# A change to a kernel

A Trainium2 kernel in raw Bass. Each change is traced through the code before it is run; then its result is given, and at the end why.

## The inputs

From the reference program:

~~~python
kernel_name = 'mk_adaln_d1_jaxref_r8_e7a46e'
~~~

The reference program's inputs, by name, type and shape:

~~~text
L0_attn_x: float32 [4, 512, 256]
L0_attn_wq: float32 [2048, 256]
L0_attn_wk: float32 [2048, 256]
L0_attn_wv: float32 [2048, 256]
L0_attn_wo: float32 [256, 2048]
L0_attn_q_norm_w: float32 [128]
L0_attn_k_norm_w: float32 [128]
L0_attn_rope_cos: float32 [256, 64]
L0_attn_rope_sin: float32 [256, 64]
L0_ffn_gate_weight: float32 [64, 256]
L0_ffn_Wg: float32 [64, 176, 256]
L0_ffn_Wu: float32 [64, 176, 256]
L0_ffn_Wd: float32 [64, 256, 176]
L0_ffn_Sg: float32 [352, 256]
L0_ffn_Su: float32 [352, 256]
L0_ffn_Sd: float32 [256, 352]
L0_c: float32 [4, 256]
L0_wmod: float32 [256, 1536]
~~~

## The kernel

This version passes the check below. Parts that the changes do not touch are left out, as marked.

~~~python
from contextlib import ExitStack
import concourse.bass as bass
from concourse import mybir
F32 = mybir.dt.float32
I32 = mybir.dt.int32
U32 = mybir.dt.uint32
F32R = mybir.dt.float32r
ALU = mybir.AluOpType
ACT = mybir.ActivationFunctionType
X = mybir.AxisListType.X
P = 128
B, T, D = 4, 512, 256
TT = T // P
NT = B * TT
NTOK = B * T
KC = D // P
H, DH = 16, 128
CAP = 50.0
E, M = 64, 176
MC = 88
MS = 352
K, NG, GS, TG = 6, 8, 8, 3
C = 96
# ... lines 24 to 41 stand in the diff
SPREAD = {9: (0, 3), 10: (3, 4), 11: (7, 4), 12: (11, 1), 13: (12, 4), 14: (16, 4), 15: (20, 4)}
def build(nc, x, wqkv, wo, qkw, cossin, ct, wmod, gate, sgu, sd, wgu, wd, out):
    with ExitStack() as ctx:
        def sb(name, shape, dt=F32):
            return ctx.enter_context(nc.sbuf_tensor(name, shape, dt))
        def sem(name):
            return ctx.enter_context(nc.semaphore(name))
        ps = ctx.enter_context(nc.psum_tensor("ps", [P, 8, 512], F32))
        h2_d = nc.dram_tensor("h2_rows", (NTOK, D), F32, kind="Internal").ap()
        buf_d = nc.dram_tensor("slot_rows", (E * C, RW), F32, kind="Internal").ap()
# ... lines 52 to 58 stand in the diff
        modt = sb("modt", [P, 4, B])
        w95 = sb("w95", [P, NT, E])
        ident = sb("ident", [P, P])
        neghalf = sb("neghalf", [P, 8])
        gates = sb("gates", [P, KC, E])
        wge = sb("wge", [P, GEARLY, KC, 2 * M])
        wde = sb("wde", [MR, EARLY, 2, D])
        warena = sb("warena", [P, KC * H * 3 * DH])
        wq = warena[:].rearrange("p (k h c) -> p k h c", k=KC, h=H)
        wos = sb("wos", [P, H, D])
        arena2 = sb("arena2", [P, 8704])
        at = [0]
        def part(n):
# ... lines 72 to 86 stand in the diff
        lrow = sb("lrow", [E, RW])
        lidx = sb("lidx", [E, 1], I32)
        sq = part(TT * 2 * DH).rearrange("p (i c d) -> p i c d", i=TT, c=2)
        qn = part(TT * DH).rearrange("p (i d) -> p i d", i=TT)
        kr = part(TT * DH).rearrange("p (i d) -> p i d", i=TT)
        on = part(TT * DH).rearrange("p (i d) -> p i d", i=TT)
        ot = part(T)
        yacc = part(TT * D).rearrange("p (i d) -> p i d", i=TT)
# ... lines 95 to 97 left out
        rat = [at[0] - KC * 6 * D - 6 * D]
        def again(shape, dt=F32):
# ... lines 100 to 112 left out
        h2s = again([KC, T])
# ... lines 114 to 139 left out
        sc = sb("sc", [P, KC, B])
# ... lines 141 to 149 stand in the diff
        acts = warena[:, 2560:2560 + NACT * T].rearrange("p (m t) -> p m t", m=NACT)
        sg = warena[:, 5120:5120 + 2 * T].rearrange("p (a t) -> p a t", a=2)
        h2t = warena[:, half:half + B * KC * T].rearrange("p (b k t) -> p b k t", b=B, k=KC)
        sds = wos[:, 8:11, :]
        w95t = warena[0:E, 2 * NT * D:2 * NT * D + NTOK]
        o95 = vx[0:E, 0:D]
        lastf = vx[0:E, D:D + 1]
        o95g = pay[:].rearrange("p i d -> p (i d)")[0:E, 0:B * D].rearrange("p (b d) -> p b d", b=B)
# ... lines 158 to 186 stand in the diff
        trir = sb("trir", [P, P], F32R)
# ... lines 188 to 192 left out
        iotae = sb("iotae", [P, E])
# ... lines 194 to 209 stand in the diff
        ys = [sem(f"ys{a}") for a in range(NACC)]
        o95s = [sem(f"o95s{i}") for i in range(ORING)]
        acc_in = [sem(f"acc_in{b}") for b in range(B)]
        block = ctx.enter_context(nc.Block())
        sflat = ps[:, 4:7, :].rearrange("p a c -> p (a c)")
        yps = ps[:, 4:6, :].rearrange("p a (u d) -> p (a u) d", d=D)
        def cnt(b, n):
            return b * H + (n + 1)
        def head(n):
            return n % H if isinstance(n, int) else n
        def some(count):
            return not (isinstance(count, int) and count <= 0)
# ... lines 222 to 235 left out
        def _(sp):
# ... lines 237 to 243 left out
            sp.dma_start(css[:], cossin).then_inc(s["ld_small"], 16)
            sp.dma_start(wq[:, :, nf:H, :], wqkv[:, :, nf:H, :]).then_inc(s["ld_wqkv"], 16)
# ... lines 246 to 262 stand in the diff
            def rows_of(b):
                sp.dma_start(rcur[:].rearrange("p c d -> p (c d)"),
                             mod_d[b, 0:3, :].rearrange("c d -> (c d)").unsqueeze(0).to_broadcast([P, 3 * D])).then_inc(s["rows_in"], 16)
# ... lines 266 to 271 stand in the diff
                sp.dma_start(h2_rows[:, bass.ds(b, 1)].squeeze(1), pay[:, :, 0:D]).then_inc(s["h2_out"], 16)
# ... lines 273 to 280 left out
            sp.wait_ge(s["wl_rdy"], cnt(B - 1, 7))
# ... lines 282 to 333 stand in the diff
            for b in range(B):
                sp.wait_ge(s["cmb"], b + 1)
                sp.dma_start(out[b * T:(b + 1) * T].rearrange("(i p) d -> p i d", p=P), xs[:, b * TT:(b + 1) * TT, :]).then_inc(s["outd"], 16)
            sp.wait_ge(s["outd"], 16 * B)
# ... lines 338 to 345 stand in the diff
            pool.wait_ge(s["consts"], 3)
            pool.affine_select(out=ident[:], in_=ident[:], compare_op=ALU.not_equal, fill=1.0, base=0,
                               pattern=[[-1, P]], channel_multiplier=1).then_inc(s["consts"], 1)
# ... lines 349 to 355 stand in the diff
            pool.memset(lrow[:, D + 1:D + K], 0.0).then_inc(s["lrow_rdy"], 1)
            pool.iota(lrow[:, D + K:TOK], pattern=[[0, K]], base=0, channel_multiplier=1, allow_small_or_imprecise_dtypes=True).then_inc(s["lrow_rdy"], 1)
# ... lines 358 to 360 left out
            pool.iota(iota96[:], pattern=[[C, E]], base=0, channel_multiplier=0, allow_small_or_imprecise_dtypes=True).then_inc(s["consts"], 1)
            pool.iota(iotat[:], pattern=[[P, NT]], base=0, channel_multiplier=1, allow_small_or_imprecise_dtypes=True).then_inc(s["consts"], 1)
# ... lines 363 to 381 stand in the diff
                d = prob[:, OFF[3]:OFF[3] + P]
                pool.affine_select(out=d, in_=d, compare_op=ALU.is_ge, fill=0.0, base=0,
# ... lines 384 to 389 left out
            def period(b, p):
# ... lines 391 to 396 left out
                first, many = SPREAD[p] if static and p in SPREAD and has_before(b) else (0, 0)
# ... lines 398 to 401 left out
                    norms(b, p + 2)
# ... lines 403 to 416 stand in the diff
                for p in range(SIDE, H):
# ... lines 418 to 429 left out
            pool.indirect_dma_start(lrow[:, 0:D], None, h2_d, bass.IndirectOffsetOnAxis(ap=lidx[:, 0:1], axis=0),
                                    bounds_check=NTOK - 1, oob_is_err=False).then_inc(s["last_gat"], 16)
            for i in range(TT // 2, TT):
# ... lines 433 to 444 stand in the diff
            act_ = nc.scalar.activation
            a.wait_ge(s["ld_c"], 16)
# ... lines 447 to 471 left out
            def cap(b, n):
                for q, (j, w) in ((1, (0, 512)), (2, (1, 384)), (2, (3, 128)), (3, (2, 256))):
                    a.wait_ge(s["s_rdy"], 3 * cnt(b, n) + (q - 3))
                    act_(prob[:, OFF[j]:OFF[j] + w], sflat[:, OFF[j]:OFF[j] + w], ACT.Tanh,
                         scale=rn[:, bass.ds(head(n), 1), TT + j:TT + j + 1].squeeze(1)).then_inc(s["capped"], 1)
            def exps(b, n):
                a.wait_ge(s["capped"], 4 * cnt(b, n))
# ... lines 479 to 485 stand in the diff
                a.wait_ge(s["qt_ps"], cnt(b, n))
                act_(qth[:], ps[:, 2, :], ACT.Copy).then_inc(s["qth_rdy"], 1)
# ... lines 488 to 497 left out
            def period(b, p):
                static = isinstance(p, int)
                cap(b, p)
                if some(cnt(b, p - 1)):
# ... lines 502 to 507 stand in the diff
                if isinstance(p, int) and p == 4 and has_before(b):
# ... lines 509 to 538 left out
            def shared_silu(j):
                mw = MSC[j % 3][1]
                a.wait_ge(s["sg_ps"], j + 1)
# ... lines 542 to 547 stand in the diff
            shared_silu(2)
# ... lines 549 to 560 left out
            def e_orow(e, base):
                a.wait_ge(s["dn_ps"], base + e + 1)
# ... lines 563 to 602 stand in the diff
                v.wait_ge(s["aggr"], TT * (l + 1))
# ... lines 604 to 612 left out
            def h_low(b):
                for k in range(KC):
                    v.wait_ge(s["h_high"], KC * b + k + 1)
                    tt(htl[:, k, :], full[:, k, :], hth[:, k, :].bitcast(F32), ALU.subtract).then_inc(s["ht_rdy"], 1)
            def weights_low(b, n):
# ... lines 618 to 634 stand in the diff
            def h2_modulated(b):
                v.wait_ge(s["xn_rdy"], TT * (ln2(b) + 1))
# ... lines 637 to 643 stand in the diff
                ins.then_inc(s["hmod"], 2)
# ... lines 645 to 657 left out
            def qk_t(b, n):
                v.wait_ge(s["qth_rdy"], cnt(b, n))
                tt(qtl[:], ps[:, 2, :], qth[:].bitcast(F32), ALU.subtract).then_inc(s["qt_rdy"], 1)
# ... lines 661 to 673 stand in the diff
                nc.vector.reciprocal(rden[:, 0:3], o3[:, :, DH]).then_inc(s["den_rdy"], 1)
                nc.vector.reciprocal(rden[:, 3:4], ps[:, 6, 256 + DH:257 + DH]).then_inc(s["den_rdy"], 1)
# ... lines 676 to 689 left out
                    v.wait_ge(s["rt"], STEPS * b + rt[0])
# ... lines 691 to 702 stand in the diff
                rt[0] = 0
# ... lines 704 to 714 left out
            def route_experts(b):
                max8(b, w8, tmp, K)
# ... lines 717 to 723 stand in the diff
                step(b, tt(pay[:, :, D:D + K], w8[:, :, 0:K], e3(rs, K), ALU.mult), False)
                step(b, cp(pay[:, :, TOK].bitcast(I32), iotat[:, bass.ds(b * TT, TT)]), False)
# ... lines 726 to 758 left out
            def rows_clamped():
                v.wait_ge(s["clamp"], 3)
                ts(mrow[:, 0:4:3, :], mrow[:, 0:4:3, :], 0.25, None, ALU.max).then_inc(s["clamp"], 1)
                v.wait_ge(s["clamp"], 4)
# ... lines 763 to 770 stand in the diff
                    if p == 1:
# ... lines 772 to 844 left out
            for b in range(B - 1):
                for p in range(SIDE, H):
                    period(b, p)
                for p in range(SIDE):
                    period(b + 1, p)
# ... lines 850 to 870 stand in the diff
                    v.wait_ge(s["x_shared"], b)
                tt(shr[:, 2 * q:2 * q + 2, :], ps[:, 4 + q, :].rearrange("p (i d) -> p i d", i=2),
                   rgb[:, b:b + 1, :].to_broadcast([P, 2, D]), ALU.mult).then_inc(s["shr_rdy"], 1)
            def shared_res(b):
                v.wait_ge(s["shr_rdy"], 2 * b + 2)
                xb = xs[:, b * TT:(b + 1) * TT, :]
                tt(xb, xb, shr, ALU.add).then_inc(s["x_shared"], 1)
            def shared_add(b):
# ... lines 879 to 884 stand in the diff
            ln_stats(ln2(B - 1), B - 1)
# ... lines 886 to 917 left out
            shared_mul(10)
# ... lines 919 to 928 stand in the diff
                tt(act[:, e % 2], ps[0:C, 1 + e % 2, M:2 * M], gact[:, e % 2], ALU.mult).then_inc(s["act_rdy"], 1)
            def e_act_t(e, base):
                v.wait_ge(s["tr2_ps"], base + e + 1)
                cp(actt[:, e % 2], ps[0:MC, 3, 0:2 * C].rearrange("p (m c) -> p m c", m=2)).then_inc(s["actt_rdy"], 1)
            def e_period(e, base):
# ... lines 934 to 960 stand in the diff
            last_added(2)
# ... lines 962 to 966 left out
        def _(pe):
# ... lines 968 to 1004 left out
            def qk_t(b, n):
                pe.wait_ge(s["q_scaled"], cnt(b, n))
                pe.wait_ge(s["v_copied"], cnt(b, n))
                for i in range(TT):
                    last = pe.transpose(ps[:, 2, i * P:(i + 1) * P], qn[:, i, :], ident[:])
                last.then_inc(s["qt_ps"], 1)
                for i in range(TT):
                    last = pe.transpose(ps[:, 3, i * P:(i + 1) * P], kr[:, i, :], ident[:])
                last.then_inc(s["kt_ps"], 1)
# ... lines 1014 to 1022 stand in the diff
                        pe.wait_ge(s["rows_sb"], 1)
                    for m, (kp, qp) in enumerate(((kth, qth), (kth, qtl), (ktl, qth))):
                        last = mm(sflat[:, OFF[j]:OFF[j] + w], kp[:, j * P:(j + 1) * P], qp[:, T - w:T], start=(m == 0), stop=(m == 2))
                    if j != 1:
                        last.then_inc(s["s_rdy"], 1)
            def o_t(b, n):
                pe.wait_ge(s["o_normed"], 2 * cnt(b, n))
                for i in range(TT):
                    last = pe.transpose(ps[:, 7, i * P:(i + 1) * P], on[:, i, :], ident[:])
# ... lines 1032 to 1040 stand in the diff
                    pe.wait_ge(s["ot_rdy"], cnt(b, n - 1))
# ... lines 1042 to 1124 left out
            for b in range(B - 1):
                for p in range(SIDE, H):
                    period(b, p)
                for p in range(SIDE):
                    period(b + 1, p)
# ... lines 1130 to 1136 stand in the diff
                if b > 0:
                    pe.wait_ge(s["shr_rdy"], 2 * b)
                for q in qs:
                    for i in range(2 * q, 2 * q + 2):
                        for m, (m0, mw) in enumerate(MSC):
                            last = mm(ps[:, 4 + q, (i % 2) * D:(i % 2 + 1) * D], acts[0:mw, (3 * b + m) % NACT, i * P:(i + 1) * P], sds[0:mw, m, :],
                                      start=(m == 0), stop=(m == 2))
# ... lines 1144 to 1150 stand in the diff
            router(B - 1)
# ... lines 1152 to 1167 left out
            shared_up(11)
# ... lines 1169 to 1175 stand in the diff
                last.then_inc(s["tr1_ps"], 1)
# ... lines 1177 to 1219 left out
def kernel(**inputs):
# ... lines 1221 to 1247 left out
    for name, v in arrays.items():
        feed[f"in_{name}"] = c(v)
        args.append(nc.dram_tensor(f"in_{name}", v.shape, F32, kind="ExternalInput").ap())
    args.append(nc.dram_tensor("out_0", (NTOK, D), F32, kind="ExternalOutput").ap())
# ... lines 1252 to 1254 left out
~~~

## The check

Each version is built for the chip and then run in the instruction-level simulator with its race detector on. The run must end, and the outputs must be finite and agree with the reference within bounds. A version can fail by a data race, a semaphore race, a deadlock, NaN or inf, wrong values, a read of memory that it has not written, or a refusal by the build. The simulator fills memory that was never written with NaN and refuses most reads of bytes that still belong to an earlier tile.

## Change 1, to the kernel above

~~~diff
--- before.py
+++ after.py
@@ -24,18 +24,21 @@
 MSC = [(0, 128), (128, 128), (256, 96)]
 OFF = [0, 512, 1024, 896]
 PW = 1536
-GEARLY = 7
+GEARLY = 5
 EARLY = 4
-RING = 13
-ORING = 4
+RING = 18
+CUTS = ((40, 4), (52, 3), (64, 2))
+ORING = 5
 XR = 8
+TR = 16
+LEAD = 6
 MR = 96
 AHEAD = 7
 SIDE = 12
 STEPS = 61
 TOK = D + 2 * K
 RW = TOK + 1
-NACC = 2
+NACC = 4
 NACT = 5
 SKIP = 8192.0
 NOTOK = 4096
@@ -52,7 +55,6 @@
         h2t_d = nc.dram_tensor("h2_transposed", (B, P, KC * T), F32, kind="Internal").ap()
         acc_d = [nc.dram_tensor(f"acc{a}", (NTOK, D), F32, kind="Internal").ap() for a in range(NACC)]
         mod_d = nc.dram_tensor("mod_rows", (B, 4, D), F32, kind="Internal").ap()
-        o95_d = nc.dram_tensor("last_rows", (E, D), F32, kind="Internal").ap()
         xs = sb("xs", [P, NT, D])
         rcur = sb("rcur", [P, 3, D])
         rgb = sb("rgb", [P, B, D])
@@ -72,15 +74,9 @@
             v = arena2[:, at[0]:at[0] + n]
             at[0] += n
             return v
-        hth = sb("hth", [P, KC, T], F32R)
-        htl = sb("htl", [P, KC, T], F32R)
-        wh = sb("wh", [P, KC, 3 * DH], F32R)
-        wl = sb("wl", [P, KC, 3 * DH], F32R)
         xn = sb("xn", [P, TT, D])
-        qth = sb("qth", [P, T], F32R)
-        qtl = sb("qtl", [P, T], F32R)
-        kth = sb("kth", [P, T], F32R)
-        ktl = sb("ktl", [P, T], F32R)
+        woh = sb("woh", [P, D], F32R)
+        wol = sb("wol", [P, D], F32R)
         prob = sb("prob", [P, PW])
         vx = sb("vx", [P, 4 * TT * (DH + 1)])
         pay = sb("pay", [P, TT, RW])
@@ -141,9 +137,7 @@
         bst = sb("bst", [P, TT, 6])
         mv = sb("mv", [P, TT, 2])
         rstd = sb("rstd", [P, TT])
-        holdp = sb("holdp", [P, 5])
         warm = sb("warm", [P, 1])
-        holdv = sb("holdv", [P, 8])
         half = H * 3 * DH
         sgus = warena[:, 0:KC * 2 * MS].rearrange("p (k u m) -> p k u m", k=KC, u=2)
         shr = warena[:, 1536:1536 + TT * D].rearrange("p (i d) -> p i d", i=TT)
@@ -158,29 +152,18 @@
         xg = arena2[:, 0:XR * RW].rearrange("p (u d) -> p u d", u=XR)
         xgt = h2s.rearrange("p k t -> p (k t)")[:, 0:2 * KC * C].rearrange("p (u k c) -> p u k c", u=2, k=KC)
         gact = h2s.rearrange("p k t -> p (k t)")[0:C, 2 * KC * C:2 * KC * C + 2 * M].rearrange("p (u m) -> p u m", u=2)
-        wcol = h2s.rearrange("p k t -> p (k t)")[0:C, 2 * KC * C + 2 * M:2 * KC * C + 2 * M + XR * (2 + K)].rearrange("p (u c) -> p u c", u=XR)
+        wcol = h2s.rearrange("p k t -> p (k t)")[0:C, 2 * KC * C + 2 * M:2 * KC * C + 2 * M + TR * (2 + K)].rearrange("p (u c) -> p u c", u=TR)
+        tokc = h2s.rearrange("p k t -> p (k t)")[0:C, 2 * KC * C + 2 * M + TR * (2 + K):2 * KC * C + 2 * M + TR * (3 + K)].bitcast(I32)
         xnf = xn[:].rearrange("p i d -> p (i d)")
         act = xnf[0:C, 0:2 * M].rearrange("p (u m) -> p u m", u=2)
         actt = xnf[0:MC, 512:512 + 4 * C].rearrange("p (u m c) -> p u m c", u=2, m=2)
-        orow = wos[0:C, 0:ORING, :]
+        orow = [wos[0:C, c, :] for c in (0, 1, 2, 3, 15)]
         late = XR * RW
-        def gu_place(v):
-            return v.rearrange("p (k m) -> p k m", k=KC)
-        def wd_place(v):
-            return v.rearrange("p (m d) -> p m d", m=2)
-        GW, DW, tail = 2 * KC * M, 2 * D, half + 4096
-        wgus = [wge[:, u] for u in range(GEARLY)]
-        wgus += [gu_place(prob[:, u * GW:(u + 1) * GW]) for u in range(2)]
-        wgus += [gu_place(arena2[:, late + u * GW:late + (u + 1) * GW]) for u in range(2)]
-        wgus += [gu_place(warena[:, tail + u * GW:tail + (u + 1) * GW]) for u in range(2)]
-        wds = [wde[:, u] for u in range(EARLY)]
-        wds += [wd_place(vx[0:MR, (u + 1) * DW:(u + 2) * DW]) for u in range(3)]
-        wds += [wos[0:MR, c:c + 2, :] for c in (4, 6, 11, 13)]
-        wds += [wd_place(arena2[0:MR, late + 2 * GW:late + 2 * GW + DW]), wd_place(warena[0:MR, tail + 2 * GW:tail + 2 * GW + DW])]
-        assert late + 2 * GW + DW <= 4096 and len(wgus) == RING and len(wds) == RING
-        accs = [warena[:, a * NT * D:(a + 1) * NT * D].rearrange("p (i d) -> p i d", i=NT) for a in range(NACC)]
+        accs = [warena[:, NT * D:2 * NT * D].rearrange("p (i d) -> p i d", i=NT), wos[:],
+                warena[:, 0:NT * D].rearrange("p (i d) -> p i d", i=NT)]
+        accs.append(accs[0])
         def acc_of(e):
-            return e % NACC
+            return e % next(n for cut, n in CUTS if e < cut)
         def adds(a, e):
             return 16 * sum(acc_of(n) == a for n in range(e))
         tri = sb("tri", [P, P])
@@ -194,16 +177,50 @@
         iota96 = sb("iota96", [P, E])
         iotat = sb("iotat", [P, NT], I32)
         iotat1 = sb("iotat1", [P, NT])
-        zrow = sb("zrow", [P, D])
-        names = """ld_x0 ld_wq0 ld_x ld_c ld_wmod ld_wmod2 ld_small ld_wqkv ld_wo ld_gate ld_sh consts fills zeros tables
+        heads = ctx.enter_context(ExitStack())
+        def hb(name, shape):
+            return heads.enter_context(nc.sbuf_tensor(name, shape, F32R))
+        hth = hb("hth", [P, KC, T])
+        htl = hb("htl", [P, KC, T])
+        wh = hb("wh", [P, KC, 3 * DH])
+        wl = hb("wl", [P, KC, 3 * DH])
+        qth = hb("qth", [P, T])
+        qtl = hb("qtl", [P, T])
+        kth = hb("kth", [P, T])
+        ktl = hb("ktl", [P, T])
+        oth = hb("oth", [P, T])
+        otl = hb("otl", [P, T])
+        heads.close()
+        late_gu = [sb("late_h", [P, KC * T]), sb("late_l", [P, KC * T]), sb("late_wh", [P, KC * 3 * DH]), sb("late_wl", [P, KC * 3 * DH])]
+        late_wd = [sb(f"late_t{i}", [P, T]) for i in range(6)]
+        def gu_place(v):
+            return v.rearrange("p (k m) -> p k m", k=KC)
+        def wd_place(v):
+            return v.rearrange("p (m d) -> p m d", m=2)
+        GW, DW, tail = 2 * KC * M, 2 * D, half + 4096
+        wgus = [wge[:, u] for u in range(GEARLY)]
+        wgus += [gu_place(arena2[:, rat[0] + u * GW:rat[0] + (u + 1) * GW]) for u in range(2)]
+        wgus += [gu_place(m[:, 0:GW]) for m in late_gu]
+        wgus += [gu_place(warena[:, tail + u * GW:tail + (u + 1) * GW]) for u in range(2)]
+        wgus += [gu_place(prob[:, u * GW:(u + 1) * GW]) for u in range(2)]
+        wgus += [gu_place(arena2[:, late + u * GW:late + (u + 1) * GW]) for u in range(2)]
+        wgus += [gu_place(rcur[:].rearrange("p c d -> p (c d)")[:, 0:GW])]
+        wds = [wde[:, u] for u in range(EARLY)]
+        wds += [wos[0:MR, c:c + 2, :] for c in (4, 6, 11, 13)]
+        wds += [wd_place(m[0:MR, :]) for m in late_wd[0:4]]
+        wds += [wd_place(vx[0:MR, (u + 1) * DW:(u + 2) * DW]) for u in range(3)]
+        wds += [wd_place(m[0:MR, :]) for m in late_wd[4:6]]
+        wds += [wd_place(arena2[0:MR, late + 2 * GW:late + 2 * GW + DW])]
+        assert late + 2 * GW + DW <= 4096 and rat[0] + 2 * GW <= 8704 and len(wgus) == RING and len(wds) == RING
+        names = """ld_x0 ld_wq0 ld_x ld_c ld_wmod ld_wmod2 ld_small ld_wqkv ld_wo ld_gate ld_sh consts fills tables
             silu_c modt_ps rows_ps modt_sb rows_sb clamp mrow_rdy mrow_out rows_in g_rdy
             wh_rdy wl_rdy h_full h_high stats aggr var_eps rstd_rdy xn_rdy hmod xt_ps ht_rdy h2t_out h2_out logit_ps
             qkv_rdy squared k_copied v_copied ss_rdy r_tmp r_rdy q_scaled qt_ps kt_ps qth_rdy kth_rdy qt_rdy kt_rdy
-            s_rdy sum_inv probs pos_w capped expd p_rdy o_rdy den_rdy o_normed ot_ps ot_rdy y_rdy y_added h2s_rdy x2_rdy
+            s_rdy sum_inv probs pos_w capped expd p_rdy o_rdy den_rdy o_normed ot_ps oth_rdy ot_rdy woh_rdy wol_rdy y_rdy y_added h2s_rdy x2_rdy
             ones_rdy lrow_rdy rt soft rt_exp sel_rdy pos_rdy lastp_rdy lastt_ps slot_rdy tabw tab_free last_in lastp_upd carry pos_used last_gat
             last_out w95_ps w95_sb ld_sh3 ld_sd sg_ps sg_act sa_rdy sdn_ps shr_rdy
             tr1_ps xgt_rdy gu_ps gact_rdy act_rdy tr2_ps actt_rdy dn_ps orow_rdy
-            wcol_rdy x_shared o95_ld o95_g cmb_ps cmb cmb2 outd""".split()
+            wcol_rdy x_shared o95_g cmb_ps cmb cmb2 outd""".split()
         s = {n: sem(n) for n in names}
         xg_in = [sem(f"xg_in{i}") for i in range(XR)]
         w_in = [sem(f"w_in{i}") for i in range(RING)]
@@ -246,17 +263,20 @@
             sp.dma_start(xs[:, TT:NT, :], xr[:, TT:NT, :]).then_inc(s["ld_x"], 16)
             sp.dma_start(wos[:], wo).then_inc(s["ld_wo"], 16)
             sp.dma_start(gates[:], gate).then_inc(s["ld_gate"], 16)
-            for u in range(GEARLY):
-                sp.dma_start(wgus[u], wgu[u]).then_inc(w_in[u], 16)
-            for u in range(EARLY):
-                sp.dma_start(wds[u], wd[u]).then_inc(w_in[u], 16)
+            def gate_ups(us):
+                for u in us:
+                    sp.dma_start(wgus[u], wgu[u]).then_inc(w_in[u], 16)
+            def downs(us):
+                for u in us:
+                    sp.dma_start(wds[u], wd[u]).then_inc(w_in[u], 16)
+            gate_ups(range(GEARLY))
+            downs(range(EARLY))
             sp.wait_ge(s["fills"], 2)
             sp.dma_start(buf_d.rearrange("(a p) c -> p a c", p=P),
                          pay[:, 0, :].unsqueeze(1).to_broadcast([P, E * C // P, RW])).then_inc(s["tables"], 16)
-            sp.wait_ge(s["zeros"], 1)
             for a in range(NACC):
                 sp.dma_start(acc_d[a].rearrange("(i p) d -> p i d", p=P),
-                             zrow[:].unsqueeze(1).to_broadcast([P, NT, D])).then_inc(s["tables"], 16)
+                             pay[:, 0, 0:D].unsqueeze(1).to_broadcast([P, NT, D])).then_inc(s["tables"], 16)
             sp.wait_ge(s["mrow_rdy"], 1)
             sp.dma_start(mod_d, mrow).then_inc(s["mrow_out"], 16)
             sp.wait_ge(s["mrow_out"], 16)
@@ -266,6 +286,7 @@
             rows_of(0)
             sp.dma_start(rgb[:], mod_d[:, 3, :].unsqueeze(0).to_broadcast([P, B, D])).then_inc(s["rows_in"], 16)
             h2_rows = h2_d.rearrange("(b i p) d -> p b i d", b=B, p=P)
+            gate_ups(range(5, 7))
             sp.sem_inc(s["tab_free"], 1)
             def batch_out(b):
                 sp.wait_ge(s["hmod"], 2 * b + 2)
@@ -282,52 +303,65 @@
             sp.wait_ge(s["h2t_out"], 16 * (B - 1))
             sp.dma_start(sgus, sgu).then_inc(s["ld_sh"], 16)
             sp.dma_start(h2t[:, 0:B - 1].rearrange("p b k t -> p b (k t)"), h2t_d[0:B - 1].rearrange("b p n -> p b n")).then_inc(s["ld_sh"], 16)
-            sp.wait_ge(s["y_rdy"], cnt(B - 1, 11))
+            sp.wait_ge(s["y_rdy"], 2 * cnt(B - 1, 11))
             sp.dma_start(sds[:, 0:2, :], sd[0:2 * P, :].rearrange("(m p) d -> p m d", p=P)).then_inc(s["ld_sd"], 16)
             sp.dma_start(sds[0:MS - 2 * P, 2, :], sd[2 * P:MS, :]).then_inc(s["ld_sd"], 16)
+            sp.wait_ge(s["qkv_rdy"], B * H)
+            gate_ups(range(7, 13))
+            sp.wait_ge(s["wol_rdy"], cnt(B - 1, H - 2))
+            downs(range(4, 8))
+            sp.wait_ge(s["s_rdy"], 3 * B * H)
+            downs(range(8, 12))
+            sp.wait_ge(s["o_rdy"], B * H)
+            gate_ups(range(13, 15))
+            downs(range(12, 15))
             sp.wait_ge(s["tabw"], 16 * TT * K * (B - 1))
             sp.sem_inc(s["tab_free"], 1)
+            sp.wait_ge(s["y_rdy"], 2 * B * H)
+            downs(range(15, 17))
+            sp.wait_ge(s["x2_rdy"], 2 * B + 1)
+            gate_ups(range(15, 17))
+            downs(range(17, 18))
             sp.wait_ge(s["hmod"], 2 * B)
             sp.dma_start(h2_rows[:, B - 1], pay[:, :, 0:D]).then_inc(s["h2_out"], 16)
             sp.wait_ge(s["h2s_rdy"], B)
             sp.dma_start(h2t_d[B - 1], h2s.rearrange("p k t -> p (k t)")).then_inc(s["h2t_out"], 16)
             sp.wait_ge(s["h2t_out"], 16 * B)
             sp.dma_start(h2t[:, B - 1].rearrange("p k t -> p (k t)"), h2t_d[B - 1]).then_inc(s["ld_sh3"], 16)
-            sp.wait_ge(s["o_rdy"], B * H)
-            sp.wait_ge(s["y_rdy"], B * H)
-            sp.wait_ge(s["x2_rdy"], 2 * B + 1)
-            for u in range(EARLY, RING):
-                if u >= GEARLY:
-                    sp.dma_start(wgus[u], wgu[u]).then_inc(w_in[u], 16)
-                sp.dma_start(wds[u], wd[u]).then_inc(w_in[u], 16)
+            gate_ups(range(17, 18))
             sp.wait_ge(s["last_gat"], 16)
             sp.wait_ge(s["tables"], 16 * (1 + NACC))
+            for e in range(XR):
+                sp.dma_start(xg[C - 1:C, e, :], lrow[e:e + 1, :]).then_inc(xg_in[e], 16)
             sp.wait_ge(s["tabw"], 16 * NT * K)
-            sp.dma_start(buf_d.rearrange("(e s) c -> e s c", e=E)[:, C - 1, :], lrow[:]).then_inc(s["last_out"], 16)
-            sp.wait_ge(s["last_out"], 16)
             for e in range(XR):
-                sp.dma_start(xg[0:C, e, :], buf_d[e * C:(e + 1) * C, :]).then_inc(xg_in[e], 16)
+                sp.dma_start(xg[0:C - 1, e, :], buf_d[e * C:(e + 1) * C - 1, :]).then_inc(xg_in[e], 16)
+                if e == 0:
+                    sp.dma_start(buf_d.rearrange("(e s) c -> e s c", e=E)[XR:E, C - 1, :], lrow[XR:E, :]).then_inc(s["last_out"], 16)
             def gate_up(e):
                 sp.wait_ge(s["gu_ps"], e + 1)
                 sp.dma_start(wgus[e % RING], wgu[e + RING]).then_inc(w_in[e % RING], 16)
             def down(e):
                 sp.wait_ge(s["dn_ps"], e + 1)
                 sp.dma_start(wds[e % RING], wd[e + RING]).then_inc(w_in[e % RING], 16)
-            def last_row(e):
-                sp.wait_ge(s["orow_rdy"], e + 1)
-                sp.dma_start(o95_d[e:e + 1], orow[C - 1:C, e % ORING, :]).then_inc(o95s[e % ORING], 16)
+            def more_sum(a):
+                sp.wait_ge(ys[a], adds(a, E))
+                for b in range(B):
+                    sp.dma_start(accs[a][:, b * TT:(b + 1) * TT], acc_d[a][b * T:(b + 1) * T].rearrange("(i p) d -> p i d", p=P)).then_inc(acc_in[b], 16)
             for e in range(E + 2):
                 if e + RING < E:
                     gate_up(e)
                 if e >= 2:
                     if e - 2 + RING < E:
                         down(e - 2)
-                    last_row(e - 2)
-            for u in range(ORING):
-                sp.wait_ge(o95s[u], 16 * (E // ORING))
-            sp.dma_start(o95, o95_d).then_inc(s["o95_ld"], 16)
+                if e == 44:
+                    more_sum(3)
+                if e == 55:
+                    more_sum(2)
             for a in range(2):
                 sp.wait_ge(ys[a], adds(a, E))
+            for u in range(ORING):
+                sp.wait_ge(o95s[u], 16 * len(range(u, E, ORING)))
             for b in range(B):
                 for a in range(2):
                     sp.dma_start(accs[a][:, b * TT:(b + 1) * TT], acc_d[a][b * T:(b + 1) * T].rearrange("(i p) d -> p i d", p=P)).then_inc(acc_in[b], 16)
@@ -338,8 +372,6 @@
             sp.wait_ge(s["h2_out"], 16 * B)
         @block.gpsimd
         def _(pool):
-            def hold(c):
-                pool.tensor_tensor(holdp[:, c:c + 1], neghalf[:, 0:1], neghalf[:, 0:1], ALU.mult)
             pool.memset(ident[:], 0.0).then_inc(s["consts"], 1)
             pool.memset(tri[:], 1.0).then_inc(s["consts"], 1)
             pool.memset(neghalf[:], -0.5).then_inc(s["consts"], 1)
@@ -349,7 +381,6 @@
             pool.affine_select(out=tri[:], in_=tri[:], compare_op=ALU.is_gt, fill=0.0, base=0,
                                pattern=[[1, P]], channel_multiplier=-1).then_inc(s["consts"], 1)
             pool.memset(vx[:], 1.0).then_inc(s["ones_rdy"], 1)
-            pool.memset(zrow[:], 0.0).then_inc(s["zeros"], 1)
             pool.memset(pay[:, :, 0:TOK], 0.0).then_inc(s["fills"], 1)
             pool.memset(pay[:, :, TOK:RW].bitcast(I32), NOTOK).then_inc(s["fills"], 1)
             pool.memset(lrow[:, D:D + 1], 1.0).then_inc(s["lrow_rdy"], 1)
@@ -363,19 +394,16 @@
             pool.iota(iotat1[:], pattern=[[P, NT]], base=1, channel_multiplier=1, allow_small_or_imprecise_dtypes=True).then_inc(s["consts"], 1)
             def ln_rstd(l):
                 pool.wait_ge(s["aggr"], TT * (l + 1))
-                hold(3)
                 pool.tensor_scalar(rstd[:], mv[:, :, 1], 1e-5, None, ALU.add).then_inc(s["var_eps"], 1)
                 pool.wait_ge(s["var_eps"], l + 1)
                 pool.tensor_tensor(rstd[:], rstd[:], neghalf[:, 0:TT], ALU.pow).then_inc(s["rstd_rdy"], 1)
             def norms(b, n):
                 pool.wait_ge(s["ss_rdy"], cnt(b, n))
-                hold(2)
                 pool.tensor_scalar(rtmp[:], ss[:], 1.0 / DH, 1e-6, ALU.mult, ALU.add).then_inc(s["r_tmp"], 1)
                 pool.wait_ge(s["r_tmp"], cnt(b, n))
                 pool.tensor_tensor(rn[:, bass.ds(head(n), 1), :].squeeze(1), rtmp[:], neghalf[:], ALU.pow).then_inc(s["r_rdy"], 1)
             def mask(b, n):
                 pool.wait_ge(s["expd"], cnt(b, n))
-                hold(0 if not isinstance(n, int) or n % 2 else 4)
                 d = prob[:].rearrange("p (a c) -> p a c", a=3)[:, :, 0:P]
                 pool.affine_select(out=d, in_=d, compare_op=ALU.is_ge, fill=0.0, base=0,
                                    pattern=[[0, 3], [1, P]], channel_multiplier=-1).then_inc(s["p_rdy"], 1)
@@ -403,14 +431,13 @@
                 if many:
                     if p < SIDE:
                         pool.wait_ge(s["slot_rdy"], TT * b if p == SIDE - 1 else TT * (b - 1) + (first + min(many, 3) - 1) // K + 1)
-                        hold(1)
                     table(ik[first:first + min(many, 3)])
             ln_rstd(0)
             norms(0, 0)
             norms(0, 1)
             for p in range(2):
                 period(0, p)
-            with pool.Fori(2, SIDE) as p:
+            for p in range(2, SIDE):
                 period(0, p)
             pool.wait_ge(s["tables"], 16 * (1 + NACC))
             for b in range(B - 1):
@@ -433,12 +460,12 @@
                 pool.wait_ge(s["slot_rdy"], TT * (B - 1) + i + 1)
                 table(ik[i * K:(i + 1) * K])
             for e in range(E):
-                pool.wait_ge(xg_in[e % XR], 16 * (e // XR + 1))
+                pool.wait_ge(s["wcol_rdy"], 2 * e + 2)
                 pool.wait_ge(s["orow_rdy"], e + 1)
                 if e >= NACC:
                     pool.wait_ge(ys[acc_of(e)], adds(acc_of(e), e))
-                pool.indirect_dma_start(acc_d[acc_of(e)], bass.IndirectOffsetOnAxis(ap=xg[0:C, e % XR, TOK:TOK + 1].bitcast(I32), axis=0),
-                                        orow[0:C, e % ORING, :], None, bounds_check=NTOK - 1, oob_is_err=False,
+                pool.indirect_dma_start(acc_d[acc_of(e)], bass.IndirectOffsetOnAxis(ap=tokc[:, e % TR:e % TR + 1], axis=0),
+                                        orow[e % ORING], None, bounds_check=NTOK - 1, oob_is_err=False,
                                         compute_op=ALU.add).then_inc(ys[acc_of(e)], 16)
         @block.scalar
         def _(a):
@@ -479,7 +506,11 @@
                 act_(prob[:, 0:1280], prob[:, 0:1280], ACT.Exp, scale=CAP).then_inc(s["expd"], 1)
             def out_t(b, n):
                 a.wait_ge(s["ot_ps"], cnt(b, n))
-                act_(ot, ps[:, 7, :], ACT.Copy).then_inc(s["ot_rdy"], 1)
+                act_(oth[:], ps[:, 7, :], ACT.Copy).then_inc(s["oth_rdy"], 1)
+            def wo_high(b, n):
+                if some(cnt(b, n - 1)):
+                    a.wait_ge(s["y_rdy"], 2 * cnt(b, n - 1))
+                act_(woh[:], wos[:, bass.ds(head(n), 1), :].squeeze(1), ACT.Copy).then_inc(s["woh_rdy"], 1)
             def qk_high(b, n):
                 if some(cnt(b, n - 1)):
                     a.wait_ge(s["s_rdy"], 3 * cnt(b, n - 1))
@@ -502,6 +533,8 @@
                     out_t(b, p - 1)
                 if not (is_last(b) and static and p == H - 1):
                     qk_high(b, p + 1)
+                if some(cnt(b, p - 1)):
+                    wo_high(b, p - 1)
                 exps(b, p)
                 if isinstance(p, int) and p == 3 and has_before(b):
                     h2_static(b - 1)
@@ -542,6 +575,7 @@
                 if j >= 2:
                     a.wait_ge(s["sa_rdy"], j - 1)
                 act_(sg[0:mw, j % 2, :], ps[0:mw, 2 * (j % 2), :], ACT.Silu).then_inc(s["sg_act"], 1)
+            wo_high(B - 1, H - 1)
             shared_silu(0)
             shared_silu(1)
             out_t(B - 1, H - 1)
@@ -563,40 +597,46 @@
                 if e >= ORING:
                     a.wait_ge(ys[acc_of(e - ORING)], adds(acc_of(e - ORING), e - ORING + 1))
                     a.wait_ge(o95s[e % ORING], 16 * (e // ORING))
-                a.wait_ge(s["wcol_rdy"], base + e + 1)
-                act_(orow[:, e % ORING, :], ps[0:C, 4 + e % 2, 0:D], ACT.Copy,
-                     scale=wcol[:, e % XR, 0:1]).then_inc(s["orow_rdy"], 1)
-            def e_rows(e, base):
-                n = e + XR - ORING
-                a.wait_ge(ys[acc_of(e - ORING)], adds(acc_of(e - ORING), e - ORING + 1))
-                a.dma_start(xg[0:C, n % XR, :], buf_d[bass.ds((base + n) * C, C), :]).then_inc(xg_in[n % XR], 16)
+                a.wait_ge(s["wcol_rdy"], 2 * e + 2)
+                act_(orow[e % ORING], ps[0:C, 4 + e % 2, 0:D], ACT.Copy,
+                     scale=wcol[:, e % TR, 0:1]).then_inc(s["orow_rdy"], 1)
+            def e_last_row(e):
+                a.wait_ge(s["orow_rdy"], e + 1)
+                a.dma_start(o95[e:e + 1, :], orow[e % ORING][C - 1:C, :]).then_inc(o95s[e % ORING], 16)
+            def e_rows(n):
+                if n == XR:
+                    a.wait_ge(s["last_out"], 16)
+                a.wait_ge(s["wcol_rdy"], 2 * (n - XR) + 2)
+                a.dma_start(xg[0:C, n % XR, :], buf_d[n * C:(n + 1) * C, :]).then_inc(xg_in[n % XR], 16)
             def e_period(e, base):
                 if e == 0 and isinstance(base, int):
                     e_xgt(0, 0)
                 if not (isinstance(base, int) and base + e + 1 >= E):
                     e_xgt(e + 1, base)
                 e_silu(e, base)
+                if e >= 3:
+                    e_last_row(e - 3)
                 if not (isinstance(base, int) and base + e < 2):
                     e_orow(e - 2, base) if e >= 2 or isinstance(base, int) else e_orow(e - 2 + XR, base - XR)
-                if ORING <= e < E - (XR - ORING):
-                    e_rows(e, base)
+                if XR <= e + LEAD < E:
+                    e_rows(e + LEAD)
             for e in range(E):
                 e_period(e, 0)
+            e_last_row(E - 3)
             e_orow(E - 2, 0)
+            e_last_row(E - 2)
             e_orow(E - 1, 0)
+            e_last_row(E - 1)
             for q in range(4):
                 a.wait_ge(s["w95_ps"], q + 1)
                 act_(w95t[:, q * T:(q + 1) * T], ps[0:E, (6 + q) % 8, :], ACT.Copy).then_inc(s["w95_sb"], 1)
         @block.vector
         def _(v):
             tt, ts, cp = nc.vector.tensor_tensor, nc.vector.tensor_scalar, nc.vector.tensor_copy
-            def hold(c):
-                nc.vector.memset(holdv[:, c:c + 1], 0.0)
             def ln_stats(l, b):
                 for i in range(TT):
                     nc.vector.bn_stats(bst[:, i, :], xs[:, bass.ds(b * TT + i, 1), :].squeeze(1)).then_inc(s["stats"], 1)
                 v.wait_ge(s["stats"], TT * (l + 1))
-                hold(1)
                 for i in range(TT):
                     nc.vector.bn_aggr(mv[:, i, :], bst[:, i, :]).then_inc(s["aggr"], 1)
             def ln_norm(l, b):
@@ -618,17 +658,15 @@
                 v.wait_ge(s["wh_rdy"], cnt(b, n))
                 tt(wl[:], wq[:, :, bass.ds(head(n), 1), :].squeeze(2), wh[:].bitcast(F32), ALU.subtract).then_inc(s["wl_rdy"], 1)
             def x_attended(b):
-                v.wait_ge(s["y_added"], cnt(b, H - 1))
+                v.wait_ge(s["y_added"], 2 * cnt(b, H - 1))
                 v.wait_ge(s["rows_in"], 16 * (b + 2))
                 tt(yacc, yacc, rcur[:, 0:1, :].to_broadcast([P, TT, D]), ALU.mult).then_inc(s["x2_rdy"], 1)
                 v.wait_ge(s["x2_rdy"], 2 * b + 1)
                 xb = xs[:, bass.ds(b * TT, TT), :]
                 tt(xb, xb, yacc, ALU.add).then_inc(s["x2_rdy"], 1)
                 v.wait_ge(s["x2_rdy"], 2 * b + 2)
-                hold(0)
             def h2_scaled(b):
                 v.wait_ge(s["aggr"], TT * (ln2(b) + 1))
-                hold(6)
                 for i in range(TT):
                     nc.vector.scalar_tensor_tensor(out=xn[:, i, :], in0=xs[:, bass.ds(b * TT + i, 1), :].squeeze(1), scalar=mv[:, i, 0:1],
                                                    in1=rcur[:, 2, :], op0=ALU.subtract, op1=ALU.mult).then_inc(s["xn_rdy"], 1)
@@ -637,7 +675,6 @@
                 v.wait_ge(s["rstd_rdy"], ln2(b) + 1)
                 v.wait_ge(s["tables"], 16 * (1 + NACC))
                 v.wait_ge(s["tab_free"], b + 1)
-                hold(7)
                 for i in range(TT):
                     ins = nc.vector.scalar_tensor_tensor(out=pay[:, i, 0:D], in0=xn[:, i, :], scalar=rstd[:, i:i + 1],
                                                          in1=rcur[:, 1, :], op0=ALU.mult, op1=ALU.add)
@@ -661,13 +698,21 @@
                 v.wait_ge(s["kth_rdy"], cnt(b, n))
                 nc.vector.scalar_tensor_tensor(out=ktl[:], in0=ps[:, 3, :], scalar=g[:, bass.ds(head(n), 1)], in1=kth[:].bitcast(F32),
                                                op0=ALU.mult, op1=ALU.subtract).then_inc(s["kt_rdy"], 1)
+            def out_low(b, n):
+                v.wait_ge(s["oth_rdy"], cnt(b, n))
+                tt(otl[:], ps[:, 7, :], oth[:].bitcast(F32), ALU.subtract).then_inc(s["ot_rdy"], 1)
+            def wo_low(b, n):
+                v.wait_ge(s["woh_rdy"], cnt(b, n))
+                tt(wol[:], wos[:, bass.ds(head(n), 1), :].squeeze(1), woh[:].bitcast(F32), ALU.subtract).then_inc(s["wol_rdy"], 1)
             def y_add(b, n):
-                v.wait_ge(s["y_rdy"], cnt(b, n))
-                if isinstance(n, int) and n == 0:
-                    cp(yacc, yps).then_inc(s["y_added"], 1)
-                    return
-                v.wait_ge(s["y_added"], cnt(b, n - 1))
-                tt(yacc, yps, yacc, ALU.add).then_inc(s["y_added"], 1)
+                for q in range(2):
+                    ya, yp = yacc[:, 2 * q:2 * q + 2, :], yps[:, 2 * q:2 * q + 2, :]
+                    v.wait_ge(s["y_rdy"], 2 * cnt(b, n) + (q - 1))
+                    if isinstance(n, int) and n == 0:
+                        cp(ya, yp).then_inc(s["y_added"], 1)
+                    else:
+                        v.wait_ge(s["y_added"], 2 * cnt(b, n - 1) + (q - 1))
+                        tt(ya, yp, ya, ALU.add).then_inc(s["y_added"], 1)
             def o_norm(b, n):
                 v.wait_ge(s["o_rdy"], cnt(b, n))
                 o3 = ps[:, 7, 0:3 * (DH + 1)].rearrange("p (i d) -> p i d", i=3)
@@ -691,12 +736,10 @@
             def e3(ap, n):
                 return ap.unsqueeze(2).to_broadcast([P, TT, n])
             def max8(b, v8, src, keep):
-                hold(2)
                 for i in range(TT):
                     step(b, nc.vector.max(v8[:, i, :], src[:, i, :]), i == TT - 1)
                 step(b, nc.vector.memset(v8[:, :, keep:8], -1.0))
             def taken(b, c, out, v8, src):
-                hold(c)
                 for i in range(TT):
                     step(b, nc.vector.match_replace(out[:, i, :], v8[:, i, :], src[:, i, :], -1.0), i == TT - 1)
             def route_soft(b):
@@ -717,7 +760,6 @@
                 taken(b, 5, left, w8, tmp)
                 ts(selr[:], left, 0.0, None, ALU.is_lt).then_inc(s["sel_rdy"], 1)
             def route_counts(b):
-                hold(3)
                 for i in range(TT):
                     step(b, nc.vector.max_index(ei[:, i, :], w8[:, i, :], tmp[:, i, :]), i == TT - 1)
                 step(b, cp(pay[:, :, D + K:TOK], ei[:, :, 0:K]))
@@ -763,8 +805,12 @@
                 nc.vector.scalar_tensor_tensor(out=mrow[:, 0:4:3, :], in0=sign, scalar=-1.0, in1=mrow[:, 0:4:3, :],
                                                op0=ALU.add, op1=ALU.mult).then_inc(s["mrow_rdy"], 1)
             def period(b, p):
+                if some(cnt(b, p - 1)):
+                    out_low(b, p - 1)
                 if not (is_last(b) and isinstance(p, int) and p == H - 1):
                     qk_t(b, p + 1)
+                if some(cnt(b, p - 1)):
+                    wo_low(b, p - 1)
                 if not has_before(b) and isinstance(p, int) and p < 2:
                     rows_signed() if p == 0 else rows_clamped()
                 if isinstance(p, int) and has_before(b):
@@ -850,21 +896,20 @@
             for p in range(SIDE, H):
                 period(B - 1, p)
             def x_most(b):
-                v.wait_ge(s["y_added"], cnt(b, H - 2))
+                v.wait_ge(s["y_added"], 2 * cnt(b, H - 2))
                 xb = xs[:, b * TT:(b + 1) * TT, :]
                 v.wait_ge(s["rows_in"], 16 * (b + 2))
                 tt(yacc, yacc, rcur[:, 0:1, :].to_broadcast([P, TT, D]), ALU.mult).then_inc(s["x2_rdy"], 1)
                 v.wait_ge(s["x2_rdy"], 2 * b + 1)
                 tt(xb, xb, yacc, ALU.add).then_inc(s["x2_rdy"], 1)
             def x_last(b):
-                v.wait_ge(s["y_rdy"], cnt(b, H - 1))
+                v.wait_ge(s["y_rdy"], 2 * cnt(b, H - 1))
                 v.wait_ge(s["x2_rdy"], 2 * b + 2)
                 xb = xs[:, b * TT:(b + 1) * TT, :]
-                tt(yacc, yps, rcur[:, 0:1, :].to_broadcast([P, TT, D]), ALU.mult).then_inc(s["y_added"], 1)
-                v.wait_ge(s["y_added"], cnt(b, H - 1))
+                tt(yacc, yps, rcur[:, 0:1, :].to_broadcast([P, TT, D]), ALU.mult).then_inc(s["y_added"], 2)
+                v.wait_ge(s["y_added"], 2 * cnt(b, H - 1))
                 tt(xb, xb, yacc, ALU.add).then_inc(s["x2_rdy"], 1)
                 v.wait_ge(s["x2_rdy"], 2 * b + 3)
-                hold(0)
             def shared_half(b, q):
                 v.wait_ge(s["sdn_ps"], 2 * b + (q + 1))
                 if b > 0:
@@ -879,6 +924,8 @@
                 shared_half(b, 0)
                 shared_half(b, 1)
                 shared_res(b)
+            wo_low(B - 1, H - 1)
+            out_low(B - 1, H - 1)
             x_most(B - 1)
             shared_mul(1)
             x_last(B - 1)
@@ -919,10 +966,11 @@
             shared_mul(11)
             shared_add(3)
             def e_weight(e):
-                v.wait_ge(xg_in[e % XR], 16 * (e // XR + 1))
-                nc.vector.scalar_tensor_tensor(out=wcol[:, e % XR, 2:2 + K], in0=xg[0:C, e % XR, D + K:TOK], scalar=float(e),
+                v.wait_ge(xg_in[e % XR], 16 * (e // XR + 2))
+                cp(tokc[:, e % TR:e % TR + 1], xg[0:C, e % XR, TOK:TOK + 1].bitcast(I32)).then_inc(s["wcol_rdy"], 1)
+                nc.vector.scalar_tensor_tensor(out=wcol[:, e % TR, 2:2 + K], in0=xg[0:C, e % XR, D + K:TOK], scalar=float(e),
                                                in1=xg[0:C, e % XR, D:D + K], op0=ALU.is_equal, op1=ALU.mult,
-                                               accum_out=wcol[:, e % XR, 0:1]).then_inc(s["wcol_rdy"], 1)
+                                               accum_out=wcol[:, e % TR, 0:1]).then_inc(s["wcol_rdy"], 1)
             def e_mul(e, base):
                 v.wait_ge(s["gact_rdy"], base + e + 1)
                 v.wait_ge(s["gu_ps"], base + e + 1)
@@ -934,27 +982,45 @@
                 e_mul(e, base)
                 if not (isinstance(base, int) and base + e < 1):
                     e_act_t(e - 1, base)
+            def more_scaled(a, b):
+                sl = slice(b * TT, (b + 1) * TT)
+                v.wait_ge(acc_in[b], 16 * (4 - a))
+                tt(accs[a][:, sl], accs[a][:, sl], rgb[:, b:b + 1, :].to_broadcast([P, TT, D]), ALU.mult).then_inc(s["cmb2"], 1)
+            def more_added(a, b):
+                sl = slice(b * TT, (b + 1) * TT)
+                if b == 0:
+                    v.wait_ge(s["x_shared"], B * (4 - a))
+                v.wait_ge(s["cmb2"], B * (3 - a) + b + 1)
+                tt(xs[:, sl], xs[:, sl], accs[a][:, sl], ALU.add).then_inc(s["x_shared"], 1)
             def last_added(b):
                 sl = slice(b * TT, (b + 1) * TT)
                 v.wait_ge(s["cmb_ps"], b + 1)
-                if b == 0:
-                    v.wait_ge(s["x_shared"], B)
+                v.wait_ge(s["x_shared"], 2 * B + b + 1)
                 tt(xs[:, sl], xs[:, sl], ps[:, 2 * b:2 * b + 2, :].rearrange("p a (u d) -> p (a u) d", d=D), ALU.add).then_inc(s["x_shared"], 1)
             def sums_added(b):
                 sl = slice(b * TT, (b + 1) * TT)
-                v.wait_ge(acc_in[b], 32)
+                v.wait_ge(acc_in[b], 64)
                 tt(accs[0][:, sl], accs[0][:, sl], accs[1][:, sl], ALU.add).then_inc(s["cmb2"], 1)
-                v.wait_ge(s["cmb2"], 2 * b + 1)
+                v.wait_ge(s["cmb2"], 2 * B + 2 * b + 1)
                 tt(accs[0][:, sl], accs[0][:, sl], rgb[:, b:b + 1, :].to_broadcast([P, TT, D]), ALU.mult).then_inc(s["cmb2"], 1)
-                v.wait_ge(s["cmb2"], 2 * b + 2)
-                v.wait_ge(s["x_shared"], B + b + 1)
+                v.wait_ge(s["cmb2"], 2 * B + 2 * b + 2)
+                v.wait_ge(s["x_shared"], 3 * B + b + 1)
                 tt(xs[:, sl], xs[:, sl], accs[0][:, sl], ALU.add).then_inc(s["cmb"], 1)
+            e_weight(0)
             for e in range(E):
                 e_period(e, 0)
-                e_weight(e)
+                if e + 1 < E:
+                    e_weight(e + 1)
+                for a, first, many in ((3, 47, 8), (2, E - 6, 6)):
+                    if first <= e < first + many:
+                        n = e - first
+                        more_added(a, n // 2) if n % 2 else more_scaled(a, n // 2)
             e_act_t(E - 1, 0)
-            v.wait_ge(s["o95_ld"], 16)
+            for u in range(ORING):
+                v.wait_ge(o95s[u], 16 * len(range(u, E, ORING)))
             tt(o95g, o95.unsqueeze(1).to_broadcast([E, B, D]), rgb[0:E], ALU.mult).then_inc(s["o95_g"], 1)
+            more_scaled(2, 3)
+            more_added(2, 3)
             last_added(0)
             last_added(1)
             sums_added(0)
@@ -1014,9 +1080,9 @@
             def scores(b, n):
                 pe.wait_ge(s["qt_rdy"], cnt(b, n))
                 pe.wait_ge(s["kt_rdy"], cnt(b, n))
-                if some(cnt(b, n - 2)):
-                    pe.wait_ge(s["y_added"], cnt(b, n - 2))
                 for j, w in ((0, 512), (1, 384), (3, 128), (2, 256)):
+                    if j < 2 and some(cnt(b, n - 2)):
+                        pe.wait_ge(s["y_added"], 2 * cnt(b, n - 2) + (j - 1))
                     if j == 2 and some(cnt(b, n - 1)):
                         pe.wait_ge(s["o_normed"], 2 * cnt(b, n - 1))
                     elif j == 2:
@@ -1032,9 +1098,12 @@
                 last.then_inc(s["ot_ps"], 1)
             def proj(b, n):
                 pe.wait_ge(s["ot_rdy"], cnt(b, n))
-                for i in range(TT):
-                    last = mm(yps[:, i, :], ot[:, i * P:(i + 1) * P], wos[:, bass.ds(head(n), 1), :].squeeze(1), start=True, stop=True)
-                last.then_inc(s["y_rdy"], 1)
+                pe.wait_ge(s["wol_rdy"], cnt(b, n))
+                for i in range(TT):
+                    for m, (op, wp) in enumerate(((oth, woh), (oth, wol), (otl, woh))):
+                        last = mm(yps[:, i, :], op[:, i * P:(i + 1) * P], wp[:], start=(m == 0), stop=(m == 2))
+                    if i % 2:
+                        last.then_inc(s["y_rdy"], 1)
             def pv(b, n):
                 pe.wait_ge(s["p_rdy"], 2 * cnt(b, n))
                 if some(cnt(b, n - 1)):
@@ -1130,7 +1199,7 @@
             for p in range(SIDE, H):
                 period(B - 1, p)
             o_t(B - 1, H - 1)
-            pe.wait_ge(s["y_added"], cnt(B - 1, H - 2))
+            pe.wait_ge(s["y_added"], 2 * cnt(B - 1, H - 2))
             proj(B - 1, H - 1)
             def shared_down(b, qs=(0, 1)):
                 pe.wait_ge(s["sa_rdy"], b * 3 + 3)
@@ -1144,7 +1213,7 @@
                     last.then_inc(s["sdn_ps"], 1)
             shared_up(2)
             shared_up(3)
-            pe.wait_ge(s["y_added"], cnt(B - 1, H - 1))
+            pe.wait_ge(s["y_added"], 2 * cnt(B - 1, H - 1))
             h2_t(B - 1)
             pe.wait_ge(s["ld_sd"], 32)
             shared_down(0, (0,))
@@ -1169,7 +1238,7 @@
             shared_down(3)
             pe.wait_ge(s["shr_rdy"], 2 * B)
             def tr1(e):
-                pe.wait_ge(xg_in[e % XR], 16 * (e // XR + 1))
+                pe.wait_ge(xg_in[e % XR], 16 * (e // XR + 2))
                 pe.wait_ge(s["xgt_rdy"], e)
                 for k in range(KC):
                     last = pe.transpose(ps[:, 0, k * C:(k + 1) * C], xg[0:C, e % XR, k * P:(k + 1) * P], ident[0:C, 0:C])
~~~

### Trace

1. Diff order, effects only.
- Constants: GEARLY 5, RING 18, ORING 5, NACC 4, new CUTS, TR, LEAD.
- `o95_d` and `zrow` go. The fp32r head buffers move into `heads`, closed and reused as `late_gu`/`late_wd`. New `woh`, `wol`, `oth`, `otl`.
- `wcol`/`tokc` are rings of TR in `h2s`. `orow` is a list of `wos` rows; `accs` has four entries, `accs[3]` being `accs[0]`.
- SP: staged weight loads, `lrow` straight into `xg`, `more_sum(3)` and `more_sum(2)` inside the expert loop.
- Pool: dummy `hold` operations removed, Fori unrolled, scatter offsets from `tokc`.
- ACT: `wo_high`, `out_t` to `oth`, `e_last_row`, `e_rows(n)`.
- DVE: `out_low`, `wo_low`, halved `y_add`, `more_scaled`, `more_added`.
- PE: three-term `proj`, `y_rdy` and `y_added` counted twice per head.

2. Do the reused head bytes get overwritten early? `late_h` to `late_wl` have 1024, 1024, 768, 768 words, the same as hth, htl, wh, wl. Their loads follow `sp.wait_ge(s["qkv_rdy"], B * H)`. `late_t0..3` follow `s_rdy` 3*B*H, after the last scores. `late_t4`, `late_t5` (oth, otl) follow `y_rdy` 2*B*H. Each load follows the last reader's increment.

3. Other weight places. wos rows 4 to 7 and 11 to 14 load after `wol_rdy` of head 14. prob and vx load after `o_rdy` B*H. The arena tail ends at 2152+1408+512 = 4072, inside the yacc range, and waits `x2_rdy` 2B+1, which only `x_last` reaches. rcur (704 of 768 words) waits `hmod` 2B. Slots 5 and 6 start at `rat[0]`; the lines that fill that region are left out.

4. Zeros for `acc_d`: `pay[:, 0, 0:D]` is zeroed under `fills`, which SP waits for. DVE overwrites pay only after `s["tables"], 16 * (1 + NACC)` = 80. Closed.

5. Projection. `proj` writes bank 4 for i = 0, 1 (y_rdy 2cnt-1), then bank 5 (2cnt). `y_add` q=0 waits 2cnt-1 and q=1 waits 2cnt. Scores j=0 (bank 4) waits `y_added` 2cnt(n-2)-1; j=1 (bank 5) waits the full value. Each start clears bits of a bank whose earlier group is complete, so nothing is lost. Bank 7 is read by ACT, then by DVE after `oth_rdy`; PE reuses it after `ot_rdy`, now given by DVE. `x_last` adds 2, keeping the total even.

6. Could woh deadlock? `wo_high(b, p-1)` waits for `y_rdy` of head p-2. Its DVE partner `wo_low(p-1)` and `proj(p-1)` come later. In the first trip cnt(0,-1) = 0, so no wait. For head 15, ACT runs `wo_high`, two silus with no `sa_rdy` wait, then `out_t`. No cycle shows in the printed lines; the PE period body is left out.

7. The `hold` removals: most stood beside a semaphore wait, and each wrote a scratch column that nothing in the printed lines reads. The printed data orders still rest on waits such as `s["aggr"]`, `s["r_tmp"]`.

8. xg ring. For e < 8 two DMAs raise `xg_in[e]` to 32, matching `16 * (e // XR + 2)`. `e_rows(8)` runs in ACT period 2, waits `last_out` and `wcol_rdy` 2; `tr1` of expert 0 was seen through `e_xgt`. Expert 8 then waits 48, which only the third DMA can complete. The row split leaves `buf_d` rows of experts 0 to 7 untouched by the `last_out` write.

9. tokc slot e%16: is expert e-16's scatter done when `e_weight(e)` writes? `e_rows(e)` is issued in ACT period e-6, after `e_orow(e-11)` waited `ys` for scatter e-16. Ordered. Columns end at 736+144 = 880 of 1024.

10. Scatter sums. `acc_of` is e%4 below 40, e%3 to 51, e%2 to 63. Pool waits `adds(acc, e)` before each new scatter onto one sum, so the ACT wait for `adds(.., e-4)` cannot be met by a newer scatter. Orow reuse also waits `o95s`, whose next DMA on that slot comes after that wait.

11. Now `acc_in`. SP at e == 44 calls `more_sum(3)`: four DMAs, 16 on each `acc_in[b]`. At e == 55 `more_sum(2)` adds 16 more to the same four semaphores. DVE waits `acc_in[b]` at `16 * (4 - a)`: 16 for a=3, 32 for a=2. Can the second set start before DVE's wait for 16 has passed?

12. SP between them: `gate_up` ends at e=45, `down` ends with e-2=45, waiting `dn_ps` 46. From e=48 to 55 it waits on nothing until `sp.wait_ge(ys[2], adds(2, E))`. SP itself never waits on `acc_in`.

13. What does ys[2] complete imply? Accumulator 2 is last used by e=50 (50%3 = 2). That scatter needs `orow_rdy` 51, so `dn_ps` 51, so DVE's `e_act_t(50)`, inside `e_period(51)`. `tr2(51)` could at most also need `e_mul(51)`, in the same period. DVE's added operations after iterations 47 to 50 are scaled and added for b=0 and b=1. `more_scaled(3, 2)` comes after `e_period(51)`, `more_scaled(3, 3)` after `e_period(53)`. Nothing printed puts those waits before SP's next DMAs.

14. So `acc_in[3] >= 16` can be met by some increments of the accs[3] load and some of the accs[2] load. The Trainium skill says of DMAs sharing a semaphore that a wait can pass before the earlier one has landed, and that completion is not FIFO per issuing engine; being on SP's queue does not help. In likely timing the first load, issued several experts earlier, has landed, so the values would probably be right; the order is still missing.

15. The same at the end. `more_scaled(2, 3)` waits `acc_in[3] >= 32` after the loop. SP's final loads wait for `ys[0]`, `ys[1]` and `o95s`, which imply only `e_act_t(63)`, issued just before. The a=0 and a=1 increments on `acc_in[3]` are therefore not ordered with that wait either.

16. Are the bytes safe? `accs[0]` and `accs[3]` are the same words. The final load needs expert 63, hence DVE past iteration 59, where `more_added(2, 0)` waits `x_shared` 8, all of a=3. `accs[1]` = wos is rewritten only after both `ys` and all `o95s`. The fault is thus on the semaphore, not mainly on the sums' bytes.

17. Weighing: banks, rings and reused bytes close on printed waits. The remaining fault is `acc_in`, shared by loads in flight with partial-threshold waits, at b=2 and 3 for a=3 and again at b=3 for a=2. It is unordered on every schedule by dependency, though the values may come out right. The forecast is a semaphore race, with a pass possible only if unseen lines add the missing order or the detector judges only the actual times.

Verdict before the run: it fails with a semaphore race (chance of passing: 27 in 100).

### Result

The version failed with a semaphore race.

~~~text
SemaphoreRace: SP (I-363) increments semaphore 252:acc_in2 from 16 to 32 and is not ordered after DVE (I-6755)'s wait for it >= 16, which can be met by SP (I-350) (incremented it to 16) and also by this update: on hardware the wait may pass after either.
~~~

## Trying a fix

Steps 11 to 14 found this fault: `acc_in2` going from 16 to 32 is `more_sum(2)` on SP (I-363), the wait for 16 is DVE's `more_scaled(3, 2)` (I-6755), and I-350 is the load of `more_sum(3)`. Step 15 gives the same slip at the last loads. SP must wait for the earlier count.

~~~diff
--- before.py
+++ after.py
@@ -348,4 +348,6 @@
                 sp.wait_ge(ys[a], adds(a, E))
                 for b in range(B):
+                    if a < 3:
+                        sp.wait_ge(acc_in[b], 16 * (3 - a))
                     sp.dma_start(accs[a][:, b * TT:(b + 1) * TT], acc_d[a][b * T:(b + 1) * T].rearrange("(i p) d -> p i d", p=P)).then_inc(acc_in[b], 16)
             for e in range(E + 2):
@@ -364,4 +366,5 @@
                 sp.wait_ge(o95s[u], 16 * len(range(u, E, ORING)))
             for b in range(B):
+                sp.wait_ge(acc_in[b], 32)
                 for a in range(2):
                     sp.dma_start(accs[a][:, b * TT:(b + 1) * TT], acc_d[a][b * T:(b + 1) * T].rearrange("(i p) d -> p i d", p=P)).then_inc(acc_in[b], 16)
~~~

SP issues the second load only after `acc_in[b]` reached 16 and the last two only after 32, so every uncounted increment follows the counted ones. The last two need no wait between them, since DVE counts both to 64. SP waits only on its own issued loads, so no deadlock arises, and no semaphore is added. The `x_shared` and `cmb2` counts close on the printed lines; a fault in the final combination's left-out lines is the remaining risk. Chance of passing: 87 in 100.

The patched version passed the check.

The pass confirms that the two waits suffice together; no run tested the hunk before the last loads alone, and the patched version was not run on a chip. The patch cures the fault. Its waits for `b` = 0 and 1 in `more_sum(2)`, and for `b` = 0 to 2 before the last loads, repeat an order that DVE's progress already gave. For one batch, the load of `more_sum(2)` may no longer be in flight together with that of `more_sum(3)`, nor the last two loads together with either; the last two may still be in flight together.

## Why change 1 failed

The rule: an increment that a `>=` wait did not count is safe when ordered after that wait, or after the increments that the wait counted. The patch supplies the second kind. Before the change each `acc_in[b]` had one DVE wait, for the full 32, so no load was left uncounted.

The Trainium skill's DMA page supports the rule for the chip: with two DMAs in flight on one semaphore, a wait can pass before the earlier has landed. A chip is therefore exposed to reading unfinished `accs[3]`, though that load was issued several experts earlier.

The trace in hindsight. Steps 11 to 14 decided it, and they hold. Recounted, 50 % 3 = 2, and `more_scaled(3, 2)` comes at iteration 47 + 4 = 51, after `e_period(51)`.

Step 13's bound, "could at most also need `e_mul(51)`", rests on PE lines left out; the result agrees with it. Step 6 also leans on the unseen PE period body.

Step 15 names the same fault at the final loads, against `more_scaled(2, 3)`. The printed waits bear it out, but the failing run stopped earlier, and the patched version waits there as well, so no run showed it by itself.

To carry over. When several DMA loads raise one semaphore and a consumer waits for partial counts with `wait_ge`, check that each later load is issued only after the consumer's earlier wait has passed, or after the earlier loads' increments have arrived, separately for every index. A wait on another chain, here the scatters' `ys[2]`, may cover only the first indices.
